# A change to a kernel

A Trainium2 kernel in Tile for eight cores. Each change is traced through the code before it is run; then its result is given, and at the end why.

## The inputs

From the reference program:

~~~python
kernel_name = 'mk_adaln_d1_jaxref_r8_5e7944'
~~~

The reference program's inputs, by name, type and shape, before any split over the cores:

~~~text
L0_attn_x: bfloat16 [16, 512, 128]
L0_attn_w_qkv: bfloat16 [3072, 128]
L0_attn_w_out: bfloat16 [128, 1024]
L0_ffn_Wqkv: bfloat16 [384, 128]
L0_ffn_bqkv: bfloat16 [384]
L0_ffn_Wo: bfloat16 [128, 128]
L0_ffn_bo: bfloat16 [128]
L0_ffn_g1: bfloat16 [128]
L0_ffn_be1: bfloat16 [128]
L0_ffn_g2: bfloat16 [128]
L0_ffn_be2: bfloat16 [128]
L0_ffn_Wg: bfloat16 [8, 128]
L0_ffn_W1: bfloat16 [8, 128, 512]
L0_ffn_b1: bfloat16 [8, 512]
L0_ffn_W2: bfloat16 [8, 512, 128]
L0_ffn_b2: bfloat16 [8, 128]
L0_c: bfloat16 [16, 128]
L0_wmod: bfloat16 [128, 768]
~~~

## The kernel

This version passes the check below. Parts that the changes do not touch are left out, as marked.

~~~python
from concourse import mybir
import concourse.bass as bass
import numpy as np
import ml_dtypes
from concourse.kernels.custom_comms.mesh import tile_mesh_allgather_device
BF = mybir.dt.bfloat16
F32 = mybir.dt.float32
A = mybir.AluOpType
F = mybir.ActivationFunctionType
NPBF = ml_dtypes.bfloat16
def input_shard_spec():
    return {}
def _pos(i):
    return (i % 8) * 4 + i // 8
def _tables():
    inv = 1.0 / 10000.0 ** (np.arange(0, 64, 2) / 64.0)
    rt = np.zeros((128, 96, 128), np.float32)
    for blk in range(3):
        for i in range(32):
            ang = (32 * blk + _pos(i)) * inv
            cs, sn = np.cos(ang), np.sin(ang)
            r = np.zeros((64, 64))
# ... lines 23 to 32 left out
        for tau in range(2):
# ... lines 34 to 50 left out
    ident = np.eye(128, dtype=np.float32)
    bm = (np.arange(128)[:, None] // 16 == np.arange(128)[None, :] // 16).astype(np.float32)
# ... lines 53 to 56 left out
    dm1 = np.tile((np.eye(8) - 1.0).reshape(1, 64), (128, 1)).astype(np.float32)
    bfc = np.concatenate([bm, sel.reshape(128, 128), dm1, m64, m32, sel4], axis=1).astype(NPBF)
    iota = np.tile(np.arange(8, dtype=np.float32), (128, 4))
    f32c = np.concatenate([ident, iota], axis=1).astype(np.float32)
    return rt.astype(NPBF), m.astype(NPBF), ident.astype(NPBF), bfc, selt.reshape(128, 2048).astype(NPBF), f32c
def kernel(tc, ins, outs):
# ... lines 63 to 73 left out
    BIAS = 0.8
    def pick(ca, cd):
        if load[0] + ca * BIAS <= load[1] + cd:
            load[0] += ca * BIAS
            return "a"
        load[1] += cd
        return "d"
    def evac(out, in_, n=512, eng=None):
        if (eng or pick(n / 1.2 + 55, n / 0.96 + 65)) == "a":
            return s.activation(out, in_, F.Copy)
        return v.tensor_copy(out, in_)
    def urgent(gen, off=400):
        while True:
            with tc.high_priority(offset=off):
                try:
                    next(gen)
                except StopIteration:
                    return
            yield
# ... lines 93 to 98 left out
    ):
        def bw(shape, dt=F32):
            return ba(shape, dt)
        def ba(shape, dt=F32):
            return ps.tile(shape, dt, name="ba", bufs=5)
        def bo(shape, dt=F32):
            return ba(shape, dt)
        def bm(shape, dt=F32):
            return ps.tile(shape, dt, name="bm", bufs=3)
        with tc.block(name="main", schedule_with_timeline_sim=True):
            x = ins["L0_attn_x"]
            wqkv = ins["L0_attn_w_qkv"]
            xs = cst.tile([128, 3, 512], BF, name="xs")
            def load_x(blk):
                t0 = (pid * 64 + 480) % 512 if blk == 0 else pid * 64 + 32 * (blk - 1)
                nc.sync.dma_start(out=xs[:, blk, :], in_=x[:, bass.ds(t0, 32), :].rearrange("b (th tl) c -> th b (tl c)", tl=4))
            rt = {}
            def load_rt(blk):
                rt[blk] = big.tile([128, 32, 128], BF, name=f"rt{blk}", tag="rt", bufs=3)
                nc.sync.dma_start(out=rt[blk][:], in_=d_rt[:, 32 * blk:32 * blk + 32, :])
            c_t = cst.tile([16, 128], BF, name="c_t")
            wkn = big.tile([128, 8, 128], BF, name="wkn", tag="PG", bufs=8)
            wqn = big.tile([128, 8, 128], BF, name="wqn", tag="PG", bufs=8)
            wvn = big.tile([128, 8, 128], BF, name="wvn", tag="PG", bufs=8)
            won = big.tile([128, 1024], BF, name="won", tag="PG", bufs=8)
            identt = cst.tile([128, 128], BF, name="identt")
            ident = identt[:]
            wmod = cst.tile([128, 768], BF, name="wmod")
            bfc = cst.tile([128, 580], BF, name="bfc")
# ... lines 128 to 143 left out
            eps5 = cst.tile([128, 1], F32, name="eps5")
            g.memset(eps5[:], 1e-5)
            eps6 = cst.tile([128, 1], F32, name="eps6")
            g.memset(eps6[:], 1e-6)
            ones4 = cst.tile([4, 128], BF, name="ones4")
            g.memset(ones4[:], 1.0)
            zer = cst.tile([1, 512], BF, name="zer")
            g.memset(zer[:], 0.0)
            ones1 = cst.tile([1, 128], BF, name="ones1")
            g.memset(ones1[:], 1.0)
            mask = cst.tile([128, 2, 32], BF, name="mask")
# ... lines 155 to 161 left out
            selt_t = cst.tile([128, 1024], BF, name="selt_t")
            nc.sync.dma_start(out=selt_t[:], in_=d_selt[:, 0:1024])
            sel8_t = cst.tile([8, 1024], BF, name="sel8_t")
# ... lines 165 to 167 left out
            f32c = cst.tile([128, 160], F32, name="f32c")
# ... lines 169 to 171 left out
            fqkv = cst.tile([128, 3, 128], BF, name="fqkv")
            nc.sync.dma_start(out=fqkv[:], in_=ins["L0_ffn_Wqkv"][:].rearrange("(j p) c -> p j c", p=128))
            fwo = cst.tile([128, 128], BF, name="fwo")
            nc.sync.dma_start(out=fwo[:], in_=ins["L0_ffn_Wo"][:, :])
            rows = cst.tile([1, 5, 128], BF, name="rows")
            for i, n in enumerate(("bo", "g1", "be1", "g2", "be2")):
                g.dma_start(out=rows[0:1, i, :], in_=ins["L0_ffn_" + n][:].unsqueeze(0))
            bq = cst.tile([3, 128], BF, name="bq")
            g.dma_start(out=bq[:], in_=ins["L0_ffn_bqkv"][:].rearrange("(j p) -> j p", p=128))
            wg = cst.tile([8, 128], BF, name="wg")
            g.dma_start(out=wg[:], in_=ins["L0_ffn_Wg"][:, :])
            b1t = cst.tile([8, 512], BF, name="b1t")
            g.dma_start(out=b1t[:], in_=ins["L0_ffn_b1"][:, :])
            b2t = cst.tile([8, 128], BF, name="b2t")
            g.dma_start(out=b2t[:], in_=ins["L0_ffn_b2"][:, :])
            with tc.high_priority():
                pt = bm([128, 16], BF)
                pe.transpose(pt[:], c_t[:], ident[0:16, 0:16])
                sg = cst.tile([128, 5, 16], F32, name="sg")
# ... lines 191 to 198 left out
                silT = cst.tile([128, 2, 8, 16], BF, name="silT")
                sgb = sg[:, 0].unsqueeze(1).to_broadcast([128, 8, 16])
                v.tensor_copy(silT[:, 0], sgb)
                v.tensor_tensor(silT[:, 1], sgb, silT[:, 0], op=A.subtract)
# ... lines 203 to 207 left out
                modb = cst.tile([128, 2, 128], BF, name="modb")
                v.tensor_scalar(modb[:, 1], pm[0][:, 1], 1.0, None, op0=A.add)
                v.tensor_copy(modb[:, 0], pm[0][:, 0])
            modf = cst.tile([128, 2, 128], F32, name="modf")
            modg = cst.tile([128, 2, 128], F32, name="modg")
            tmpg = cst.tile([128, 2, 128], F32, name="tmpg")
            def mods_rest():
                v.tensor_copy(modf[:, 0], pm[1][:, 0])
                v.tensor_scalar(modf[:, 1], pm[1][:, 1], 1.0, None, op0=A.add)
                for i in range(2):
                    v.tensor_scalar(tmpg[:, i], pm[i][:, 2], 0.0, 2.0, op0=A.is_ge, op1=A.mult)
                    v.tensor_copy(modg[:, i], pm[i][:, 2])
                v.scalar_tensor_tensor(modg[:], modg[:], -1.0, modg[:], op0=A.mult, op1=A.max)
                v.tensor_scalar(modg[:], modg[:], 0.25, None, op0=A.max)
                v.scalar_tensor_tensor(modg[:], tmpg[:], -1.0, modg[:], op0=A.add, op1=A.mult)
            def bcn(ap, n):
                return ap.unsqueeze(1).to_broadcast([128, n, 128])
            def ln_rstd(src, n):
                st = wk.tile([128, 4, 6], F32, name="st", bufs=4)
                mv = wk.tile([128, 4, 2], F32, name="mv", bufs=4)
                for k in range(n):
                    v.bn_stats(st[:, k], src[:, k])
                for k in range(n):
                    v.bn_aggr(mv[:, k], st[:, k])
                rs = wk.tile([128, 4], F32, name="rs", bufs=4)
                s.activation(rs[:, 0:n], mv[:, 0:n, 1], F.Ln, bias=eps5[:, 0:1])
                s.activation(rs[:, 0:n], rs[:, 0:n], F.Exp, scale=-0.5)
                return mv, rs
            hT = cst.tile([128, 16, 96], BF, name="hT")
            def prep(blk):
                xv = xs[:, blk, :].rearrange("p (k c) -> p k c", k=4)
                mv, rs = ln_rstd(xv, 4)
                h = wk.tile([128, 4, 128], BF, name="h")
                for k in range(4):
                    v.tensor_scalar(h[:, k], xv[:, k], mv[:, k, 0:1], rs[:, k:k + 1], op0=A.subtract, op1=A.mult)
                ve = v if blk == 1 else g
                ve.tensor_tensor(h[:], h[:], bcn(modb[:, 1], 4), op=A.mult)
                ve.tensor_tensor(h[:], h[:], bcn(modb[:, 0], 4), op=A.add)
                ss = wk.tile([128, 4], F32, name="ss")
                junk = wk.tile([128, 128], BF, name="junk", bufs=1)
                jnk2 = wk.tile([128, 128], BF, name="jnk2", bufs=1)
# ... lines 249 to 258 left out
                for k in range(4):
                    pe.transpose(p[:, k], h[:, k], ident)
                evac(hT[:, :, 32 * blk:32 * blk + 32], p[:].rearrange("p a (t b) -> p b (a t)", b=16))
            wqT = cst.tile([128, 1024], BF, name="wqT")
            wkT = cst.tile([128, 1024], BF, name="wkT")
            def wtrans(src, dst, eng):
                p = ba([128, 8, 128], BF)
                for j in range(8):
                    pe.transpose(p[:, j], src[:, j], ident)
                dv = dst[:].rearrange("c (p j) -> c j p", j=8)
                evac(dv, p[:], 1024, eng=eng)
            woT = big.tile([128, 8, 128], BF, name="woT", tag="PG", bufs=8)
            Mh = cst.tile([128, 2, 8, 128], BF, name="Mh")
            def prep_M():
                p = ba([128, 8, 128], BF)
                for j in range(8):
                    pe.transpose(p[:, j], won[:, j * 128:(j + 1) * 128], ident)
                evac(woT[:, 0:4], p[:, 0:4])
                evac(woT[:, 4:8], p[:, 4:8])
                yield
                for hf in range(2):
                    q = [ba([128, 4, 128]) for _ in range(2)]
                    for c in range(4):
                        for par in range(2):
                            pr = slice(par * 64, par * 64 + 64)
                            pe.matmul(q[par][:, c], wvn[pr, hf * 4 + c], woT[pr, hf * 4 + c], start=True, stop=True)
                    for par in range(2):
                        evac(Mh[:, par, hf * 4:hf * 4 + 4], q[par][:])
                    yield
            LIM = 80.0
            esc = cst.tile([128, 2], F32, name="esc")
            oks = cst.tile([128, 2], F32, name="oks")
            gsum = cst.tile([128, 20], F32, name="gsum")
            gsb = cst.tile([128, 20], BF, name="gsb")
            badi = cst.tile([1, 1], mybir.dt.int32, name="badi")
            def squares(p, n, col):
                for c in range(n):
                    jk = wk.tile([128, 128], BF, name="junk", bufs=1)
                    s.activation(jk[:], p[:, c], F.Square, accum_out=gsum[:, col + c:col + c + 1])
            def flag(ok, n, col, scale):
                okb = wk.tile([4, 1], BF, name="okb", bufs=1)
                v.tensor_copy(okb[0:n], ok)
                p = bm([128, 1])
                pe.matmul(p[:], ones4[0:n], okb[0:n], start=True, stop=True)
                v.tensor_scalar(esc[:, col:col + 1], p[:], float(n), scale, op0=A.is_equal, op1=A.mult)
                v.tensor_scalar(oks[:, col:col + 1], p[:], float(n), None, op0=A.is_equal)
            def guard_attn():
                fs = wk.tile([2, 16], F32, name="fs", bufs=1)
                for t, wT in enumerate((wkT, wqT)):
                    p = ba([128, 8, 64])
                    for h in range(16):
                        w = wT[:, h * 64:h * 64 + 64]
                        pe.matmul(p[(h % 2) * 64:(h % 2) * 64 + 64, h // 2], w, w, start=True, stop=True)
                    G = wk.tile([128, 8, 64], BF, name="p2", bufs=1)
                    s.activation(G[:], p[:], F.Copy)
                    p2 = [ba([128, 8, 64]) for _ in range(2)]
                    for h in range(16):
                        r = slice((h % 2) * 64, (h % 2) * 64 + 64)
                        pe.matmul(p2[h % 2][r, h // 2], G[r, h // 2], G[r, h // 2], start=True, stop=True)
                    sq = wk.tile([128, 512], BF, name="yTf", bufs=1)
                    for hh in range(2):
                        r = slice(hh * 64, hh * 64 + 64)
                        s.activation(sq[r], p2[hh][r].rearrange("p a b -> p (a b)"), F.Square)
                    p = bm([2, 8, 64])
                    pe.matmul(p[:], sel[:, 0, 0:2], sq[:], start=True, stop=True)
                    v.tensor_reduce(fs[:, t * 8:t * 8 + 8], p[:], mybir.AxisListType.X, A.add)
                    yield
                pr = wk.tile([2, 8], F32, name="pr", bufs=1)
                v.tensor_tensor(pr[:], fs[:, 0:8], fs[:, 8:16], op=A.mult)
                v.tensor_scalar(pr[:], pr[:], (LIM / 16.0) ** 8, None, op0=A.is_le)
                ok = wk.tile([2, 1], F32, name="oka", bufs=1)
                v.tensor_reduce(ok[:], pr[:], mybir.AxisListType.X, A.min)
                flag(ok[:], 2, 0, 0.125)
                yield
            def guard_ffn():
                p = bm([128, 2, 128])
                for j in range(2):
                    pe.matmul(p[:, j], fqT[:, j], fqT[:, j], start=True, stop=True)
                G = wk.tile([128, 4, 128], BF, name="p2", bufs=1)
                v.tensor_tensor(G[:, 0:2], p[:], bcn(m32, 2), op=A.mult)
                p = bm([128, 2, 128])
                for j in range(2):
                    pe.matmul(p[:, j], G[:, j], G[:, j], start=True, stop=True)
                v.tensor_copy(G[:, 2:4], p[:])
                yield
                p = bm([128, 2, 128])
                for j in range(2):
                    pe.matmul(p[:, j], G[:, 2 + j], G[:, 2 + j], start=True, stop=True)
                squares(p, 2, 16)
                v.tensor_tensor(gsum[:, 18:20], fbf[:], fbf[:], op=A.mult)
                v.tensor_copy(gsb[:, 16:20], gsum[:, 16:20])
                p = bm([4, 4])
                pe.matmul(p[:], sel4, gsb[:, 16:20], start=True, stop=True)
                lf = wk.tile([4, 4], F32, name="lf", bufs=1)
                s.activation(lf[:], p[:], F.Ln, bias=eps5[0:4, 0:1])
                s.activation(lf[:, 0:2], lf[:, 0:2], F.Exp, scale=1.0 / 16)
                s.activation(lf[:, 2:4], lf[:, 2:4], F.Exp, scale=0.5)
                yield
                mm = wk.tile([128, 2], F32, name="mm", bufs=1)
                v.tensor_reduce(mm[:], modf[:], mybir.AxisListType.X, A.max, apply_absolute_value=True)
                p = bm([2, 128])
                pe.transpose(p[:], mm[:], idf)
                m1 = wk.tile([2, 1], F32, name="m1", bufs=1)
                v.tensor_reduce(m1[:], p[:], mybir.AxisListType.X, A.max)
                m1b = wk.tile([2, 1], BF, name="m1b", bufs=1)
                v.tensor_scalar(m1b[:], m1[:], 1.005 * float(np.sqrt(128.0)), None, op0=A.mult)
                p = bm([4, 1])
                pe.matmul(p[:], ones4[0:2, 0:4], m1b[:], start=True, stop=True)
                nrm = wk.tile([4, 1], F32, name="nrm", bufs=1)
                v.tensor_copy(nrm[:], p[:])
                u = wk.tile([4, 3], F32, name="u", bufs=1)
                v.scalar_tensor_tensor(u[:, 0:2], lf[:, 0:2], nrm[:, 0:1], lf[:, 2:4], op0=A.mult, op1=A.add)
                v.tensor_tensor(u[:, 2:3], u[:, 0:1], u[:, 1:2], op=A.mult)
                v.tensor_scalar(u[:, 2:3], u[:, 2:3], LIM * float(np.sqrt(32.0)), None, op0=A.is_le)
                flag(u[:, 2:3], 4, 1, float(1.0 / np.sqrt(32.0)))
                v.tensor_tensor(oks[0:1, 0:1], oks[0:1, 0:1], oks[0:1, 1:2], op=A.mult)
                v.tensor_scalar(badi[:], oks[0:1, 0:1], -1.0, 1.0, op0=A.mult, op1=A.add)
                yield
            def exp_true_max(sc, dst, bias, halves, scale):
                n = 128 // halves
                for j in range(4):
                    cp = wk.tile([128, 128], F32, name="yTf", bufs=1)
                    v.tensor_copy(cp[:], sc[:, j * 128:(j + 1) * 128])
                    T = ba([128, 128])
                    pe.transpose(T[:], cp[:], idf)
                    ts = wk.tile([128, 128], F32, name="ts", bufs=1)
                    v.tensor_tensor(ts[:], T[:], bias, op=A.add)
                    mx = wk.tile([128, 2], F32, name="mm", bufs=1)
                    v.tensor_reduce(mx[:, 0:halves], ts[:].rearrange("p (h k) -> p h k", h=halves), mybir.AxisListType.X, A.max)
                    for hh in range(halves):
                        v.tensor_scalar(ts[:, hh * n:(hh + 1) * n], ts[:, hh * n:(hh + 1) * n], mx[:, hh:hh + 1], None, op0=A.subtract)
                    T = ba([128, 128])
                    pe.transpose(T[:], ts[:], idf)
                    s.activation(dst[:, j * 128:(j + 1) * 128], T[:], F.Exp, scale=scale)
            def mask_bias(src):
                p = bm([128, 128], BF)
                pe.transpose(p[:], src, ident)
                bias = wk.tile([128, 128], F32, name="bias", bufs=1)
                v.tensor_scalar(bias[:], p[:], -1.0, 30000.0, op0=A.add, op1=A.mult)
                return bias
            safe = False
            Kr = big.tile([128, 128, 96], BF, name="Kr", tag="Kr", bufs=1)
            Qr = big.tile([128, 128, 64], BF, name="Qr", tag="Qr", bufs=1)
            rr2 = [0]
            def bk(shape, wide):
                rr2[0] += 1
                return ((bw, ba, bw, ba, ba)[rr2[0] % 5] if wide else bw)(shape)
            raws = {}
            def proj(nm, blk, wide):
                wT = wkT if nm == "k" else wqT
                raw = raws[nm, blk] = big.tile([128, 32, 8, 16], BF, name="raw", tag="raw", bufs=2)
                for c in range(8):
                    p = bk([128, 512], wide)
                    pe.matmul(p[:], wT[:, c * 128:(c + 1) * 128], hT[:, :, 32 * blk:32 * blk + 32], start=True, stop=True)
                    evac(raw[:, :, c, :], p[:].rearrange("p (b i) -> p i b", b=16))
                    yield
            def rot(nm, blk, wide):
                dst, t0 = (Kr, 32 * blk) if nm == "k" else (Qr, 32 * (blk - 1))
                raw = raws[nm, blk]
                for i4 in range(8):
                    p = bk([128, 4, 128], wide)
                    for i in range(4):
                        pe.matmul(p[:, i], rt[blk][:, i4 * 4 + i, :], raw[:, i4 * 4 + i].rearrange("p c b -> p (c b)"), start=True, stop=True)
                    evac(dst[:, :, t0 + i4 * 4:t0 + i4 * 4 + 4], p[:].rearrange("p i n -> p n i"))
                    yield
            Zt = {}
            Rt = [cst.tile([128, 128], BF, name=f"R{i}") for i in range(4)]
            for t in Rt:
                g.memset(t[:], 0.0)
            def attention(tau):
                xk = wk.tile([128, 8, 128], BF, name="xk")
                p = ba([128, 8, 128], BF)
                for bp in range(8):
                    for b2 in range(2):
                        pe.transpose(p[b2 * 64:b2 * 64 + 64, bp], hT[:, 2 * bp + b2, 32 * tau:32 * tau + 64], ident)
                evac(xk[:, 0:4], p[:, 0:4])
                evac(xk[:, 4:8], p[:, 4:8])
                yield
                Zs = Zt[tau] = big.tile([128, 16, 512], BF, name="Zs", bufs=1)
                zv = Zs[:].rearrange("p h (i b) -> p h i b", b=16)
                mk = mask[:, tau, :].unsqueeze(1).to_broadcast([128, 16, 32])
                P, R = {}, {}
                if safe:
                    mk4 = wk.tile([128, 4, 32], BF, name="mk4", bufs=1)
                    v.tensor_copy(mk4[:], mask[:, tau, :].unsqueeze(1).to_broadcast([128, 4, 32]))
                    bias = mask_bias(mk4[:].rearrange("p a q -> p (a q)"))
                def scores(gq):
                    sc = [ba([128, 2, 256]) for _ in range(2)]
                    PG = big.tile([128, 2, 512], BF, name="PG", tag="PG", bufs=8)
                    for par in range(2):
                        P[gq, par] = PG[:, par].rearrange("p (b n) -> p b n", b=2)
                    for bpl in range(2):
                        for c in range(8):
                            for par in range(2):
                                for b2 in range(2):
                                    b = 4 * gq + 2 * bpl + b2
                                    pr = slice(par * 64, par * 64 + 64)
                                    pe.matmul(
                                        sc[par][b2 * 64:b2 * 64 + 64, bpl, c * 32:c * 32 + 32],
                                        Kr[pr, c * 16 + b, 32 * tau:32 * tau + 64],
                                        Qr[pr, c * 16 + b, 32 * tau:32 * tau + 32],
                                        start=True, stop=True,
                                    )
                        if bpl == 0:
                            yield
                    for par in range(2):
                        sv = sc[par][:].rearrange("p b n -> p (b n)")
                        if safe:
                            exp_true_max(sv, PG[:, par], bias[:], 2, 0.125)
                        else:
                            s.activation(PG[:, par], sv, F.Exp, scale=esc[:, 0:1])
                        load[0] += 480
                    for par in range(2):
                        pv = PG[:, par].rearrange("p (a q) -> p a q", q=32)
                        (v if par == 0 else g).tensor_tensor(pv, pv, mk, op=A.mult)
                    yield
                def sums(gq):
                    S = ba([16, 128])
                    gi = 0
                    for par in range(2):
                        for bpl in range(2):
                            for qq in range(2):
                                pe.matmul(S[:], sel[:, gi], P[gq, par][:, bpl, qq * 128:qq * 128 + 128], start=gi == 0, stop=gi == 7)
                                gi += 1
                    R[gq] = Rt[gq]
                    Rl = wk.tile([16, 128], F32, name="Rl")
                    s.activation(Rl[:], S[:], F.Ln)
                    s.activation(R[gq][0:16], Rl[:], F.Exp, scale=-1.0)
                    load[0] += 350
                    yield
                def norm(gq):
                    for par in range(2):
                        rb = ba([128, 512])
                        for j in range(4):
                            pe.matmul(rb[:, j * 128:j * 128 + 128], selt[:, par * 4 + j], R[gq][:], start=True, stop=True)
                        pv = P[gq, par].rearrange("p b n -> p (b n)")
                        v.tensor_tensor(pv, pv, rb[:], op=A.mult)
                        load[1] += 600
                        yield
                def mix(gq):
                    for bpl in range(2):
                        bp = 2 * gq + bpl
                        z = [ba([128, 2, 256]) for _ in range(2)]
                        for par in range(2):
                            for b2 in range(2):
                                pr = slice(b2 * 64, b2 * 64 + 64)
                                pe.matmul(z[b2][:, par], xk[pr, bp], P[gq, par][pr, bpl], start=True, stop=True)
                        for b2 in range(2):
                            evac(zv[:, :, :, 2 * bp + b2], z[b2][:].rearrange("p a (h i) -> p (a h) i", i=32),
                                 eng="ad"[b2] if gq == 3 else None)
                        yield
                for st in (scores(0), scores(1), sums(0), scores(2), norm(0), sums(1), mix(0), scores(3), norm(1), sums(2),
                           mix(1), norm(2), sums(3), mix(2), norm(3), mix(3)):
                    yield from st
            fqT = cst.tile([128, 3, 128], BF, name="fqT")
            fwoT = cst.tile([128, 128], BF, name="fwoT")
            wgT = cst.tile([128, 8], F32, name="wgT")
            b1T = cst.tile([128, 8, 4], F32, name="b1T")
            fbf = cst.tile([128, 2], F32, name="fbf")
            fbv = cst.tile([128, 1], BF, name="fbv")
            bias_o = cst.tile([1, 128], BF, name="bias_o")
            bcs = cst.tile([128, 4, 128], F32, name="bcs")
            b2s = cst.tile([8, 2, 128], BF, name="b2s")
            w1 = big.tile([128, 8, 512], BF, name="w1", tag="rt", bufs=3)
            w2 = big.tile([128, 8, 4, 128], BF, name="w2", tag="rt", bufs=3)
            def load_w():
                nc.sync.dma_start(out=w1[:], in_=ins["L0_ffn_W1"][:].rearrange("e c f -> c e f"))
                nc.sync.dma_start(out=w2[:], in_=ins["L0_ffn_W2"][:].rearrange("e (p k) c -> p e k c", k=4))
            def prep_ffn():
                load_w()
                p = bm([128, 4, 128], BF)
                for j in range(3):
                    pe.transpose(p[:, j], fqkv[:, j], ident)
                pe.transpose(p[:, 3], fwo[:], ident)
                v.tensor_copy(fqT[:], p[:, 0:3])
                v.tensor_copy(fwoT[:], p[:, 3])
                yield
                p = bm([128, 48], BF)
                for k in range(4):
                    pe.transpose(p[:, 8 * k:8 * k + 8], b1t[:, k:512:4], ident[0:8, 0:8])
                pe.transpose(p[:, 32:40], wg[:], ident[0:8, 0:8])
                pe.transpose(p[:, 40:43], bq[:], ident[0:3, 0:3])
                v.tensor_copy(b1T[:], p[:, 0:32].rearrange("p (k e) -> p e k", e=8))
                v.tensor_copy(wgT[:], p[:, 32:40])
                v.tensor_copy(fbf[:], p[:, 40:42])
                v.tensor_copy(fbv[:], p[:, 42:43])
                p = bm([1, 128])
                pe.matmul(p[:], fbv[:], fwoT[:], start=True, stop=False)
                pe.matmul(p[:], ones1[0:1, 0:1], rows[0:1, 0, :], start=False, stop=True)
                v.tensor_copy(bias_o[:], p[:])
                yield
                p = bm([128, 4, 128])
                pe.matmul(p[:].rearrange("p a b -> p (a b)"), ones1[:], rows[0:1, 1:5, :].rearrange("o a b -> o (a b)"), start=True, stop=True)
                v.tensor_copy(bcs[:, 0:2], p[:, 0:2])
                v.tensor_tensor(bcs[:, 2:4], p[:, 2:4], bcn(modg[:, 1], 2), op=A.mult)
                yield
            x2t, yt, x2g = {}, {}, {}
            def affine(out, src, mv, rs, gain, shift, n):
                for k in range(n):
                    v.scalar_tensor_tensor(out[:, k], src[:, k], mv[:, k, 0:1], gain, op0=A.subtract, op1=A.mult)
                    v.scalar_tensor_tensor(out[:, k], out[:, k], rs[:, k:k + 1], shift, op0=A.mult, op1=A.add)
            def ffn_attn(tau):
                Zs = Zt[tau]
                xv = xs[:, tau + 1, :].rearrange("p (k c) -> p k c", k=4)
                po = bm([128, 4, 128])
                for k in range(4):
                    for h in range(16):
                        pe.matmul(po[:, k], Zs[:, h, k * 128:(k + 1) * 128], Mh[:, h // 8, h % 8], start=h == 0, stop=h == 15)
                    yield
                x2 = x2t[tau] = wk.tile([128, 4, 128], F32, name="x2")
                y = yt[tau] = wk.tile([128, 4, 128], F32, name="y")
                v.tensor_tensor(x2[:], po[:], bcn(modg[:, 0], 4), op=A.mult)
                v.tensor_tensor(x2[:], x2[:], xv, op=A.add)
                mv, rs = ln_rstd(x2, 4)
                yield
                h2 = wk.tile([128, 4, 128], F32, name="h2", bufs=1)
                affine(h2, x2, mv, rs, modf[:, 1], modf[:, 0], 4)
                yield
                p = bm([128, 512])
                for k in range(4):
                    pe.transpose(p[:, k * 128:(k + 1) * 128], h2[:, k], idf)
                h2T = wk.tile([128, 512], BF, name="h2T", bufs=1)
                evac(h2T[:], p[:], 512, eng="a")
                yield
                qk = wk.tile([128, 2, 512], BF, name="qk", bufs=1)
                p = [bm([128, 512]) for _ in range(2)]
                for j in range(2):
                    pe.matmul(p[j][:], fqT[:, j], h2T[:], start=True, stop=True)
                s.activation(qk[:, 0], p[0][:], F.Identity, bias=fbf[:, 0:1])
                v.tensor_scalar(qk[:, 1], p[1][:], fbf[:, 1:2], None, op0=A.add)
                yield
                vv = wk.tile([128, 4, 4, 33], BF, name="vv", bufs=1)
                g.memset(vv[:, :, :, 32:33], 1.0)
                p = bm([128, 4, 128])
                for k in range(4):
                    pe.matmul(p[:, k], h2T[:, k * 128:(k + 1) * 128], fqT[:, 2], start=True, stop=True)
                evac(vv[:, :, :, 0:32].rearrange("p k h d -> p (k h) d"), p[:].rearrange("p k (h d) -> p (k h) d", d=32), 512)
                yield
                p2 = wk.tile([128, 4, 4, 128], BF, name="p2", bufs=1)
                if safe:
                    bias = mask_bias(bmask)
                for h in range(4):
                    sc = bm([128, 4, 128])
                    for k in range(4):
                        pr = slice(h * 32, h * 32 + 32)
                        pe.matmul(sc[:, k], qk[pr, 1, k * 128:(k + 1) * 128], qk[pr, 0, k * 128:(k + 1) * 128], start=True, stop=True,
                                  tile_position=(h * 32, 0))
                    if safe:
                        exp_true_max(sc[:].rearrange("p k q -> p (k q)"), p2[:, h].rearrange("p k q -> p (k q)"), bias[:], 1, float(1.0 / np.sqrt(32.0)))
                    else:
                        s.activation(p2[:, h], sc[:], F.Exp, scale=esc[:, 1:2])
                    v.tensor_tensor(p2[:, h], p2[:, h], bcn(bmask, 4), op=A.mult)
                    yield
                o = wk.tile([128, 4, 4, 32], BF, name="o", bufs=1)
                for hf in range(2):
                    rr = wk.tile([128, 8, 1], F32, name="rr")
                    p = bm([128, 8, 33])
                    for k in range(2):
                        for h in range(4):
                            pe.matmul(p[:, k * 4 + h], p2[:, h, hf * 2 + k], vv[:, hf * 2 + k, h], start=True, stop=True)
                    v.reciprocal(rr[:], p[:, :, 32:33])
                    v.tensor_tensor(o[:, hf * 2:hf * 2 + 2].rearrange("p k h d -> p (k h) d"), p[:, :, 0:32], rr[:].to_broadcast([128, 8, 32]), op=A.mult)
                    yield
                p = bm([128, 512], BF)
                for k in range(4):
                    pe.transpose(p[:, k * 128:(k + 1) * 128], o[:, k].rearrange("p h d -> p (h d)"), ident)
                oT = wk.tile([128, 512], BF, name="oT", bufs=1)
                evac(oT[:], p[:], 512, eng="a")
                yield
                p = bm([128, 4, 128])
                pe.matmul(p[:], ones1[:], bias_o[:].unsqueeze(1).to_broadcast([1, 4, 128]), start=True, stop=False)
                for k in range(4):
                    pe.matmul(p[:, k], oT[:, k * 128:(k + 1) * 128], fwoT[:], start=False, stop=k == 3)
                v.tensor_tensor(y[:], p[:], h2[:], op=A.add)
                mv, rs = ln_rstd(y, 4)
                yield
                affine(y, y, mv, rs, bcs[:, 0], bcs[:, 1], 4)
                g.tensor_tensor(x2[:], x2[:], bcn(bcs[:, 3], 4), op=A.add)
                yield
            ohTt, ohbc, yTt, acct = {}, {}, {}, {}
            def route(tau):
                y = yt[tau]
                p = bm([128, 512])
                for k in range(4):
                    pe.transpose(p[:, k * 128:(k + 1) * 128], y[:, k], idf)
                yTf = wk.tile([128, 512], F32, name="yTf", bufs=1)
                v.tensor_copy(yTf[:], p[:])
                yT = yTt[tau] = wk.tile([128, 512], BF, name="yT")
                s.activation(yT[:], p[:], F.Copy)
                yield
                lg = bm([128, 4, 8])
                for k in range(4):
                    pe.matmul(lg[:, k], yTf[:, k * 128:(k + 1) * 128], wgT[:], start=True, stop=True)
                mx = wk.tile([128, 4, 8], F32, name="mx")
                ix = wk.tile([128, 4, 8], mybir.dt.uint32, name="ix")
                for k in range(4):
                    v.max(mx[:, k], lg[:, k])
                for k in range(4):
                    v.max_index(ix[:, k], mx[:, k], lg[:, k])
                ohb = wk.tile([128, 4, 8], BF, name="ohb")
                v.tensor_tensor(ohb[:], iota, ix[:, :, 0:1].to_broadcast([128, 4, 8]), op=A.is_equal)
                yield
                p = bm([8, 512], BF)
                for k in range(4):
                    pe.transpose(p[:, k * 128:(k + 1) * 128], ohb[:, k], ident)
                ohT = wk.tile([8, 512], BF, name="ohT")
                v.tensor_copy(ohT[:], p[:])
                ohTt[tau] = ohT
                ohd = tc.dram_tile([8, 512], BF, name=f"ohd{tau}")
                ohbc[tau] = big.tile([128, 8, 512], BF, name=f"ohbc{tau}", tag="rt" if tau == 0 else "raw", bufs=3 if tau == 0 else 2)
                nc.sync.dma_start(out=ohd, in_=ohT[:])
                nc.sync.dma_start(out=ohbc[tau][:], in_=ohd.unsqueeze(0).to_broadcast([128, 8, 512]))
                yield
            def prep_moe():
                rb = cst.tile([128, 4, 8, 8], BF, name="rbm")
                for k in range(4):
                    v.scalar_tensor_tensor(rb[:, k], b1T[:, :, k].unsqueeze(2).to_broadcast([128, 8, 8]), 0.0,
                                           dm1, op0=A.max, op1=A.mult)
                p = bm([8, 128])
                for k in range(4):
                    for e in range(8):
                        pe.matmul(p[:], rb[:, k, e], w2[:, e, k], start=k + e == 0, stop=k + e == 10)
                b2f = cst.tile([8, 128], F32, name="b2f")
                v.tensor_tensor(b2f[:], p[:], b2t[:], op=A.add)
                v.tensor_copy(b2s[:, 0], b2f[:])
                v.tensor_tensor(b2s[:, 1], b2f[:], b2s[:, 0], op=A.subtract)
                yield
            def moe(tau):
                po = bo([128, 4, 128])
                pe.matmul(po[:].rearrange("p k c -> p (k c)"), zer[:, 0:128], zer[:], start=True, stop=False)
                for k in range(4):
                    for hl in range(2):
                        pe.matmul(po[:, k], ohTt[tau][:, k * 128:(k + 1) * 128], b2s[:, hl], start=False, stop=False)
                for e in range(8):
                    ym = wk.tile([128, 512], BF, name="ym", bufs=2)
                    if e < 3:
                        with tc.high_priority(offset=300):
                            p = bk([128, 512], False)
                            pe.matmul(p[:], sel8[:, e], ohTt[tau][:], start=True, stop=True)
                            v.tensor_tensor(ym[:], yTt[tau][:], p[:], op=A.mult)
                    else:
                        (v if e % 2 == 0 else g).tensor_tensor(ym[:], yTt[tau][:], ohbc[tau][:, e], op=A.mult)
                    hh = wk.tile([128, 4, 512], BF, name="hh", bufs=3)
                    for f in range(4):
                        p = bk([128, 512], tau == 1)
                        pe.matmul(p[:], w1[:, e, f:512:4], ym[:], start=True, stop=True)
                        bias = b1T[:, e, f:f + 1]
                        if pick(570, 660) == "a":
                            s.activation(hh[:, f], p[:], F.Relu, bias=bias)
                        else:
                            v.tensor_scalar(hh[:, f], p[:], bias, 0.0, op0=A.add, op1=A.max)
                        yield
                    for k in range(4):
                        for f in range(4):
                            pe.matmul(po[:, k], hh[:, f, k * 128:(k + 1) * 128], w2[:, e, f], start=False, stop=e == 7 and f == 3 and k == 3)
                    yield
                acc = acct[tau] = wk.tile([128, 4, 128], F32, name="acc")
                v.tensor_tensor(acc[:], po[:], yt[tau][:], op=A.add)
                yield
            def finish(tau):
                acc = acct[tau]
                mv, rs = ln_rstd(acc, 4)
                yield
                parts = 1 if tau == 0 else 2
                if tau == 0:
                    nm = wk.tile([128, 4], F32, name="nm", bufs=1)
                    v.scalar_tensor_tensor(nm[:], mv[:, :, 0], -1.0, rs[:], op0=A.mult, op1=A.mult)
                n = 4 // parts
                for hf in range(parts):
                    zo = cst.tile([128, n, 128], BF, name=f"zo{tau}{hf}")
                    for k in range(n):
                        kk = hf * n + k
                        if tau == 0:
                            s.activation(acc[:, kk], acc[:, kk], F.Identity, bias=nm[:, kk:kk + 1], scale=rs[:, kk:kk + 1])
                            continue
                        v.scalar_tensor_tensor(acc[:, kk], acc[:, kk], mv[:, kk, 0:1], bcs[:, 2], op0=A.subtract, op1=A.mult)
                        v.scalar_tensor_tensor(zo[:, k], acc[:, kk], rs[:, kk:kk + 1], x2t[tau][:, kk], op0=A.mult, op1=A.add)
                    if tau == 0:
                        g.tensor_tensor(acc[:], acc[:], bcn(bcs[:, 2], 4), op=A.mult)
                        g.tensor_tensor(zo[:], acc[:], x2t[tau][:], op=A.add)
                    tag = "Kr" if tau == 0 else ("Qr", "raw")[hf]
                    ev = big.tile([128, 8, n * 128], BF, name=f"ev{tau}{hf}", tag=tag, bufs=2 if tag == "raw" else 1)
                    tile_mesh_allgather_device(tc, ev[:], zo[:].rearrange("p k c -> p (k c)"), "R p f -> S p R f", replica_groups=[list(range(8))])
                    o = outs[0].rearrange("b (r t th tl) c -> t th b r tl c", t=2, tl=4, th=8)[tau]
                    nc.sync.dma_start(out=o[:, :, :, hf * n:(hf + 1) * n, :].rearrange("th b r tl c -> th b r (tl c)"), in_=ev[:])
                    yield
            def run(*gens):
                live = [[gen, w] for gen, w in gens]
                while live:
                    for it in list(live):
                        for _ in range(it[1]):
                            try:
                                next(it[0])
                            except StopIteration:
                                live.remove(it)
                                break
            def chain(*gens):
                for gen in gens:
                    yield from gen
            def both(a, b):
                live = [a, b]
                while live:
                    for it in list(live):
                        try:
                            next(it)
                            yield
                        except StopIteration:
                            live.remove(it)
            def alt(*gens):
                live = list(gens)
                while live:
                    for it in list(live):
                        try:
                            next(it)
                            yield
                        except StopIteration:
                            live.remove(it)
            def alt(*gens):
                live = list(gens)
                while live:
                    for it in list(live):
                        try:
                            next(it)
                            yield
                        except StopIteration:
                            live.remove(it)
            def go(*gens):
                for gen in gens:
                    for _ in gen:
                        pass
            def run_steps(gen, n):
                for _ in range(n):
                    next(gen)
            wtrans(wkn, wkT, "a")
            prep(1)
            wtrans(wqn, wqT, "a")
            go(guard_attn())
            k1 = proj("k", 1, True)
            run_steps(k1, 3)
            prep(0)
            mods_rest()
            go(k1)
            prep(2)
            go(alt(rot("k", 1, True), proj("q", 1, True)))
            go(alt(rot("q", 1, True), proj("k", 0, True)))
            run((alt(rot("k", 0, True), proj("k", 2, True)), 1), (prep_M(), 1))
            run((attention(0), 1), (chain(alt(rot("k", 2, False), proj("q", 2, False)), rot("q", 2, False), prep_ffn(), guard_ffn()), 1))
            run((urgent(chain(ffn_attn(0), route(0)), 1500), 1), (attention(1), 1))
            go(prep_moe())
            run((moe(0), 1), (urgent(chain(ffn_attn(1), route(1)), 1500), 1))
            run((moe(1), 2), (finish(0), 1))
            run((finish(1), 1))
        bad = nc.values_load(badi[0:1, 0:1], min_val=0, max_val=1)
        with tc.If(bad == 1):
            safe = True
            for blk in range(3):
                load_rt(blk)
            Kr = big.tile([128, 128, 96], BF, name="Kr", tag="Kr", bufs=1)
            Qr = big.tile([128, 128, 64], BF, name="Qr", tag="Qr", bufs=1)
            for nm, blk in (("k", 0), ("k", 1), ("k", 2), ("q", 1), ("q", 2)):
                go(proj(nm, blk, True), rot(nm, blk, True))
            w1 = big.tile([128, 8, 512], BF, name="w1", tag="rt", bufs=3)
            w2 = big.tile([128, 8, 4, 128], BF, name="w2", tag="rt", bufs=3)
            load_w()
            for tau in range(2):
                go(attention(tau), ffn_attn(tau), route(tau), moe(tau), finish(tau))
~~~

## The check

Each version is built for the chip and then run in the instruction-level simulator with its race detector on. The run must end, and the outputs must be finite and agree with the reference within bounds. A version can fail by a data race, a semaphore race, a deadlock, NaN or inf, wrong values, a read of memory that it has not written, or a refusal by the build. The simulator fills memory that was never written with NaN and refuses most reads of bytes that still belong to an earlier tile. Tile gives a tile its slot at its first write; tiles of one tag take their slots in the order in which the code first writes them, while other ready work may be reordered; a deadlock over slots is found when the kernel is built.

## Change 1, to the kernel above

~~~diff
--- before.py
+++ after.py
@@ -269,6 +269,10 @@
                 evac(dv, p[:], 1024, eng=eng)
             woT = big.tile([128, 8, 128], BF, name="woT", tag="PG", bufs=8)
             Mh = cst.tile([128, 2, 8, 128], BF, name="Mh")
+            BIG = 65536.0
+            gaT = cst.tile([128, 16], F32, name="gaT")
+            nbm = cst.tile([128, 128], BF, name="nbm")
+            nmk = cst.tile([128, 32], BF, name="nmk")
             def prep_M():
                 p = ba([128, 8, 128], BF)
                 for j in range(8):
@@ -285,6 +289,12 @@
                     for par in range(2):
                         evac(Mh[:, par, hf * 4:hf * 4 + 4], q[par][:])
                     yield
+                v.tensor_scalar(nbm[:], bmask, -1.0, BIG, op0=A.add, op1=A.mult)
+                v.tensor_scalar(nmk[:], mask[:, 1], -1.0, BIG, op0=A.add, op1=A.mult)
+                p = bm([128, 128])
+                pe.transpose(p[:], modg[:, 0], idf)
+                v.tensor_copy(gaT[:], p[:, 0:16])
+                yield
             LIM = 80.0
             esc = cst.tile([128, 2], F32, name="esc")
             oks = cst.tile([128, 2], F32, name="oks")
@@ -421,7 +431,7 @@
                         pe.matmul(p[:, i], rt[blk][:, i4 * 4 + i, :], raw[:, i4 * 4 + i].rearrange("p c b -> p (c b)"), start=True, stop=True)
                     evac(dst[:, :, t0 + i4 * 4:t0 + i4 * 4 + 4], p[:].rearrange("p i n -> p n i"))
                     yield
-            Zt = {}
+            aTt = {}
             Rt = [cst.tile([128, 128], BF, name=f"R{i}") for i in range(4)]
             for t in Rt:
                 g.memset(t[:], 0.0)
@@ -434,8 +444,8 @@
                 evac(xk[:, 0:4], p[:, 0:4])
                 evac(xk[:, 4:8], p[:, 4:8])
                 yield
-                Zs = Zt[tau] = big.tile([128, 16, 512], BF, name="Zs", bufs=1)
-                zv = Zs[:].rearrange("p h (i b) -> p h i b", b=16)
+                aT = aTt[tau] = wk.tile([128, 32, 16], F32, name="aT")
+                Zg = {}
                 mk = mask[:, tau, :].unsqueeze(1).to_broadcast([128, 16, 32])
                 P, R = {}, {}
                 if safe:
@@ -496,6 +506,7 @@
                         load[1] += 600
                         yield
                 def mix(gq):
+                    Zg[gq] = big.tile([128, 16, 32, 4], BF, name="Zg", tag="Zg", bufs=3)
                     for bpl in range(2):
                         bp = 2 * gq + bpl
                         z = [ba([128, 2, 256]) for _ in range(2)]
@@ -504,11 +515,19 @@
                                 pr = slice(b2 * 64, b2 * 64 + 64)
                                 pe.matmul(z[b2][:, par], xk[pr, bp], P[gq, par][pr, bpl], start=True, stop=True)
                         for b2 in range(2):
-                            evac(zv[:, :, :, 2 * bp + b2], z[b2][:].rearrange("p a (h i) -> p (a h) i", i=32),
+                            evac(Zg[gq][:, :, :, 2 * bpl + b2], z[b2][:].rearrange("p a (h i) -> p (a h) i", i=32),
                                  eng="ad"[b2] if gq == 3 else None)
                         yield
-                for st in (scores(0), scores(1), sums(0), scores(2), norm(0), sums(1), mix(0), scores(3), norm(1), sums(2),
-                           mix(1), norm(2), sums(3), mix(2), norm(3), mix(3)):
+                def outp(gq):
+                    po = ba([128, 32, 4])
+                    for h in range(16):
+                        pe.matmul(po[:].rearrange("p i b -> p (i b)"), Mh[:, h // 8, h % 8], Zg[gq][:, h].rearrange("p i b -> p (i b)"), start=h == 0, stop=h == 15)
+                        if h == 7 and gq < 3:
+                            yield
+                    v.tensor_tensor(aT[:, :, 4 * gq:4 * gq + 4], po[:], gaT[:, 4 * gq:4 * gq + 4].unsqueeze(1).to_broadcast([128, 32, 4]), op=A.mult)
+                    yield
+                for st in (scores(0), scores(1), sums(0), scores(2), norm(0), sums(1), mix(0), scores(3), norm(1), urgent(outp(0)), sums(2),
+                           mix(1), norm(2), urgent(outp(1)), sums(3), mix(2), norm(3), urgent(outp(2)), mix(3), urgent(outp(3))):
                     yield from st
             fqT = cst.tile([128, 3, 128], BF, name="fqT")
             fwoT = cst.tile([128, 128], BF, name="fwoT")
@@ -558,21 +577,17 @@
                     v.scalar_tensor_tensor(out[:, k], src[:, k], mv[:, k, 0:1], gain, op0=A.subtract, op1=A.mult)
                     v.scalar_tensor_tensor(out[:, k], out[:, k], rs[:, k:k + 1], shift, op0=A.mult, op1=A.add)
             def ffn_attn(tau):
-                Zs = Zt[tau]
-                xv = xs[:, tau + 1, :].rearrange("p (k c) -> p k c", k=4)
                 po = bm([128, 4, 128])
-                for k in range(4):
-                    for h in range(16):
-                        pe.matmul(po[:, k], Zs[:, h, k * 128:(k + 1) * 128], Mh[:, h // 8, h % 8], start=h == 0, stop=h == 15)
-                    yield
+                pe.matmul(po[:].rearrange("p k c -> p (k c)"), ident, xs[:, tau + 1, :], start=True, stop=False)
+                for k in range(4):
+                    pe.matmul(po[:, k], aTt[tau][:, 8 * k:8 * k + 8].rearrange("p i b -> p (i b)"), idf, start=False, stop=k == 3)
                 x2 = x2t[tau] = wk.tile([128, 4, 128], F32, name="x2")
                 y = yt[tau] = wk.tile([128, 4, 128], F32, name="y")
-                v.tensor_tensor(x2[:], po[:], bcn(modg[:, 0], 4), op=A.mult)
-                v.tensor_tensor(x2[:], x2[:], xv, op=A.add)
-                mv, rs = ln_rstd(x2, 4)
+                mv, rs = ln_rstd(po, 4)
                 yield
                 h2 = wk.tile([128, 4, 128], F32, name="h2", bufs=1)
-                affine(h2, x2, mv, rs, modf[:, 1], modf[:, 0], 4)
+                affine(h2, po, mv, rs, modf[:, 1], modf[:, 0], 4)
+                s.activation(x2[:], po[:], F.Copy)
                 yield
                 p = bm([128, 512])
                 for k in range(4):
@@ -599,15 +614,15 @@
                     bias = mask_bias(bmask)
                 for h in range(4):
                     sc = bm([128, 4, 128])
+                    pe.matmul(sc[:], ident, bcn(nbm[:], 4), start=True, stop=False)
                     for k in range(4):
                         pr = slice(h * 32, h * 32 + 32)
-                        pe.matmul(sc[:, k], qk[pr, 1, k * 128:(k + 1) * 128], qk[pr, 0, k * 128:(k + 1) * 128], start=True, stop=True,
+                        pe.matmul(sc[:, k], qk[pr, 1, k * 128:(k + 1) * 128], qk[pr, 0, k * 128:(k + 1) * 128], start=False, stop=k == 3,
                                   tile_position=(h * 32, 0))
                     if safe:
                         exp_true_max(sc[:].rearrange("p k q -> p (k q)"), p2[:, h].rearrange("p k q -> p (k q)"), bias[:], 1, float(1.0 / np.sqrt(32.0)))
                     else:
                         s.activation(p2[:, h], sc[:], F.Exp, scale=esc[:, 1:2])
-                    v.tensor_tensor(p2[:, h], p2[:, h], bcn(bmask, 4), op=A.mult)
                     yield
                 o = wk.tile([128, 4, 4, 32], BF, name="o", bufs=1)
                 for hf in range(2):
@@ -626,13 +641,13 @@
                 evac(oT[:], p[:], 512, eng="a")
                 yield
                 p = bm([128, 4, 128])
-                pe.matmul(p[:], ones1[:], bias_o[:].unsqueeze(1).to_broadcast([1, 4, 128]), start=True, stop=False)
+                pe.matmul(p[:].rearrange("p k c -> p (k c)"), idf, h2[:].rearrange("p k c -> p (k c)"), start=True, stop=False)
+                pe.matmul(p[:], ones1[:], bias_o[:].unsqueeze(1).to_broadcast([1, 4, 128]), start=False, stop=False)
                 for k in range(4):
                     pe.matmul(p[:, k], oT[:, k * 128:(k + 1) * 128], fwoT[:], start=False, stop=k == 3)
-                v.tensor_tensor(y[:], p[:], h2[:], op=A.add)
-                mv, rs = ln_rstd(y, 4)
-                yield
-                affine(y, y, mv, rs, bcs[:, 0], bcs[:, 1], 4)
+                mv, rs = ln_rstd(p, 4)
+                yield
+                affine(y, p, mv, rs, bcs[:, 0], bcs[:, 1], 4)
                 g.tensor_tensor(x2[:], x2[:], bcn(bcs[:, 3], 4), op=A.add)
                 yield
             ohTt, ohbc, yTt, acct = {}, {}, {}, {}
@@ -803,8 +818,7 @@
             go(alt(rot("q", 1, True), proj("k", 0, True)))
             run((alt(rot("k", 0, True), proj("k", 2, True)), 1), (prep_M(), 1))
             run((attention(0), 1), (chain(alt(rot("k", 2, False), proj("q", 2, False)), rot("q", 2, False), prep_ffn(), guard_ffn()), 1))
-            run((urgent(chain(ffn_attn(0), route(0)), 1500), 1), (attention(1), 1))
-            go(prep_moe())
+            run((urgent(chain(ffn_attn(0), route(0)), 1500), 1), (attention(1), 1), (prep_moe(), 1))
             run((moe(0), 1), (urgent(chain(ffn_attn(1), route(1)), 1500), 1))
             run((moe(1), 2), (finish(0), 1))
             run((finish(1), 1))
~~~

### Trace

1. The diff, hunk by hunk:
- New tiles in `cst`: `gaT` [128,16] F32, `nbm` [128,128] BF, `nmk` [128,32] BF.
- `prep_M` gains two `tensor_scalar` writes, one fp32 transpose of `modg[:, 0]` into a `bm` bank, and a copy to `gaT`.
- `Zt` becomes `aTt`. The tile `Zs` (one slot) becomes `Zg` (tag "Zg", three slots) plus `aT` [128,32,16] F32 in `wk`.
- `mix` writes `Zg[gq]`. The new `outp(gq)` projects it into a `ba` bank and writes columns of `aT`.
- `ffn_attn` forms x + attention in PSUM `po`, reads its statistics there, and copies it to `x2` on ScalarE.
- The `bmask` multiply after Exp becomes an additive `nbm` matmul before the scores.
- `h2` joins the output projection through an `idf` matmul, and `y` is normalised straight out of PSUM.
- `prep_moe` moves into the run with `ffn_attn(0)` and `attention(1)`.

2. Are the sources of `gaT` written in time? `mods_rest()` is called before `go(k1)`, and the run with `prep_M()` comes later, so `modg` is complete. `xs` is loaded as "th b", so partition = th*16 + b. The transpose gives [c, th*16+b], and columns 0 to 15 are th = 0, b = 0..15. Hence `gaT[c, b]` is the gate, provided `modg` repeats over th, as its old use against that layout requires. Input, identity and output are all fp32. `mask` and `bmask` are constants from the omitted setup, and older code reads both. `nmk` is written and never read, which harms nothing.

3. Does `outp` compute the same projection as the removed loop? The old call had `Zs` stationary and `Mh` moving, giving [token, c]. The new call has `Mh[:, h // 8, h % 8]` stationary and `Zg[gq][:, h]` [128, 32*4] moving, giving [c, (i b)]. At h = 0, 7, 8 and 15 the indices are (0,0), (0,7), (1,0), (1,7). In `mix`, the rearrangement "p a (h i) -> p (a h) i" puts parity first, so head index h has parity h//8, which agrees. For gq = 2, bpl = 1, b2 = 1 the batch is 11: local column 3, `aT` column 8+3, `gaT` column 11. These match.

4. Does the transpose back land on the right token? For k, `aT[:, 8*k:8*k+8]` has 8*16 = 128 columns, and column (i-8k)*16+b becomes the output partition. `_pos(i)` is (i%8)*4 + i//8, so i%8 is th and i//8 is tl = k. The partition is th*16+b, exactly that of `xs`. The first matmul covers all 512 columns with start=True; the four fp32 ones use start=False, so they accumulate. The last, k = 3, carries stop. All 16 columns of `aT` are written by `outp(0..3)`, and `ffn_attn(tau)` is emitted after `attention(tau)` has ended.

5. Can the slots of "Zg" deadlock? First writes run mix(0), mix(1), mix(2), mix(3). Slots are 0, 1, 2, then slot 0 again, which needs `outp(0)` finished; `outp(0)` precedes `mix(3)` in code and needs only `Mh`, `Zg[0]` and one `ba` bank. In `attention(1)`, the first `Zg` wants the slot of tau 0's group 1, read by the earlier `outp(1)`. For `aT`, the default buffer count of `wk` is not printed. Even with one slot, tau 1's first write would await the `po` matmuls of `ffn_attn(0)`, which are emitted in that generator's first step, before `attention(1)` starts.

6. Can `outp` holding one of five `ba` banks over its mid yield block? Between its halves the other generator allocates `ba` banks for `proj` or `rot`. The second half allocates no further `ba` bank and waits on nothing of theirs, so `po` is always releasable. `urgent` changes priority only, and closes its context before each yield.

7. Do the `bm` banks hold up, with `po` and `p` now living longer? Three slots exist. `po` is held through `ln_rstd`, `affine` and the ScalarE copy; none takes another `bm` tile. The bank of the y sum is likewise released by `ln_rstd(p, 4)` and `affine(y, p, ...)`. `prep_moe` takes one `bm` tile in the first round, and its release needs only the add with `b2t`. `attention(1)` takes none outside the safe path. No cycle forms.

8. Is `prep_moe` early for any input? It reads `b1T`, `dm1`, `w2`, `b2t`. `prep_ffn()` has loaded `w2` and written `b1T` in the previous run. `b2s` is still written before `moe(0)`.

9. Does the additive mask work? `nbm` is 0 inside blocks and -65536 elsewhere, both exact in bf16; it is block-diagonal, so orientation does not matter. Masked entries become exp(about -11585) = 0. On the safe path, an additional -30000 bias is added, and the unmasked entries set the maximum. If `esc` is 0, values are 1: finite, and recomputed later.

10. Is there a bank hazard between the 128-row mask matmul and the 32-row tile at `tile_position=(h * 32, 0)`? The Trainium skill's PSUM page reports collisions for writes from different row tiles of one tiling mode. Here the first uses every row group, so it shares rows with the second, and the four k matmuls of one h share one row tile. Different h use different `sc` tiles. The skill also says MATMULs start and complete in program order. The skill does not measure this exact mix of tile sizes, so a small doubt stays.

11. Are the PSUM reads legal? Each VectorE instruction has one PSUM input: `po` or `p` as in0, with `modf`, `bcs` or `gaT` in SBUF. GpSimd's add in `ffn_attn` touches only `x2` and `bcs`. ScalarE and VectorE both read `po`; Tile serialises engines per bank. The fp32 moving operand `h2` is 512 wide, one bank of output, at the 512 limit the Trainium skill's TensorE page gives.

12. Space: `Zs` freed 16384 bytes; `Zg` takes 3*4096 = 12288. With two `wk` slots `aT` takes 4096, so the net growth is 64 + 256 + 64 = 384 bytes. The total cannot be formed with lines left out.

13. Are the numerics kept? The sums x + gated attention and h2 + projection move to fp32 PSUM, and `aT` and `h2` stay fp32 through the identity, so routing sees about the same `y`.

14. Weighing: no certain fault was met. The riskiest new access is the 32-row score matmul accumulating onto the 128-row mask write in one bank, closed by shared row groups and in-order matmuls; behind it stands the unseen space total. The expectation is that this version passes.

Verdict before the run: it passes the check (chance of passing: 77 in 100).

### Result

The version passed the check.

## Why change 1 passed

A near version read memory that it had not written, or went out of bounds:

~~~text
concourse.bass_interp.WorkerFailure: Worker process crashed during simulation: 1 (exit code 1), 2 (exit code 1), 3 (exit code 1), 4 (exit code 1), 5 (exit code 1), 6 (exit code 1), 7 (exit code 1), 8 (exit code 1)
Worker 1 raised RuntimeError: Attempt to read data for sbuf tensor gaT_218 (id: 52) accessed memory that's uninitialized
(The other workers' errors are in this exception's `raised`, and on stderr.)
~~~

From that version to this one:

~~~diff
--- before.py
+++ after.py
@@ -270,4 +270,8 @@
             woT = big.tile([128, 8, 128], BF, name="woT", tag="PG", bufs=8)
             Mh = cst.tile([128, 2, 8, 128], BF, name="Mh")
+            BIG = 65536.0
+            gaT = cst.tile([128, 16], F32, name="gaT")
+            nbm = cst.tile([128, 128], BF, name="nbm")
+            nmk = cst.tile([128, 32], BF, name="nmk")
             def prep_M():
                 p = ba([128, 8, 128], BF)
@@ -286,4 +290,10 @@
                         evac(Mh[:, par, hf * 4:hf * 4 + 4], q[par][:])
                     yield
+                v.tensor_scalar(nbm[:], bmask, -1.0, BIG, op0=A.add, op1=A.mult)
+                v.tensor_scalar(nmk[:], mask[:, 1], -1.0, BIG, op0=A.add, op1=A.mult)
+                p = bm([128, 128])
+                pe.transpose(p[:], modg[:, 0], idf)
+                v.tensor_copy(gaT[:], p[:, 0:16])
+                yield
             LIM = 80.0
             esc = cst.tile([128, 2], F32, name="esc")
@@ -423,8 +433,4 @@
                     yield
             aTt = {}
-            BIG = 65536.0
-            gaT = cst.tile([128, 16], F32, name="gaT")
-            nbm = cst.tile([128, 128], BF, name="nbm")
-            nmk = cst.tile([128, 32], BF, name="nmk")
             Rt = [cst.tile([128, 128], BF, name=f"R{i}") for i in range(4)]
             for t in Rt:
@@ -540,9 +546,4 @@
             def prep_ffn():
                 load_w()
-                v.tensor_scalar(nbm[:], bmask, -1.0, BIG, op0=A.add, op1=A.mult)
-                v.tensor_scalar(nmk[:], mask[:, 1], -1.0, BIG, op0=A.add, op1=A.mult)
-                p = bm([128, 128])
-                pe.transpose(p[:], modg[:, 0], idf)
-                v.tensor_copy(gaT[:], p[:, 0:16])
                 p = bm([128, 4, 128], BF)
                 for j in range(3):
~~~

The change could most easily have broken at `gaT`, a new tile filled by one copy and read inside the attention generator. `outp(gq)` reads it in `v.tensor_tensor(aT[:, :, 4 * gq:4 * gq + 4], po[:], gaT[:, 4 * gq:4 * gq + 4]...)`.

Here `v.tensor_copy(gaT[:], p[:, 0:16])` stands at the end of `prep_M`, and the run that holds `(prep_M(), 1)` is traced to its end before `run((attention(0), 1), ...)`. The write therefore precedes every read in code order, and Tile makes the reads wait for it.

In the near version the same lines stood in `prep_ffn`, which is last but one in the chain interleaved one for one with `attention(0)`. By count, `alt(rot("k", 2...), proj("q", 2...))` and `rot("q", 2, False)` yield 8 + 8 + 8 = 24 times first. `attention(0)` yields 17 times before `outp(0)` begins, and the `gaT` read stands after the mid yield of `outp(0)`, so it is traced in step 19; the write comes in step 25 of the chain. The read was traced before any write, so it had no writer to wait for. The message names it: "sbuf tensor gaT_218 ... uninitialized".

The rule comes from the code and the message: dependencies follow the traced order.

The trace in hindsight. The forecast was right. Step 2 decided it, but only in half: it shows that `modg` is ready for `prep_M` and never sets the `gaT` write against the interleaved reads in `outp`, nor does any later step. The line-up of the two runs closes that.

Step 6 holds: the `proj` and `rot` calls pass `False`, and `bk` then takes `bw`, which returns `ba`. Step 5 is false in "needs only `Mh`, `Zg[0]` and one `ba` bank": `outp(0)` also reads `gaT` and writes `aT`, and `gaT` is the very tile that failed in the near version; here it is written in the earlier run, so no cycle forms. Recounted: step 12's 384 bytes (16384 freed, 12288 + 4096 + 384 taken) is right if `wk` has two slots, which is unprinted.

The pass settles the space doubt and, for the simulator only, step 10's mixed row tiles; the chip was not run.

To carry over. When a change adds a tile written in one generator and read in another, count yields to see whether the write is traced before the first read; a generator run to its end beforehand is safe, one interleaved with the reader may not be.
